# A change to a kernel

A Trainium2 kernel in raw Bass. Each change is traced through the code before it is run; then its result is given, and at the end why.

## The inputs

From the reference program:

~~~python
kernel_name = 'mk_xattn_ffn_d1_seqx_r4_7105f7'
~~~

The reference program's inputs, by name, type and shape:

~~~text
x: float32 [8, 512, 256]
ctx_1024: float32 [8, 64, 256]
L0_xattn_W_q: float32 [256, 1024]
L0_xattn_W_k: float32 [256, 64]
L0_xattn_W_v: float32 [256, 64]
L0_xattn_W_o: float32 [1024, 256]
L0_ffn_in_proj_w: float32 [4, 768, 256]
L0_ffn_in_proj_b: float32 [4, 768]
L0_ffn_out_proj_w: float32 [4, 256, 256]
L0_ffn_out_proj_b: float32 [4, 256]
L0_ffn_ln1_w: float32 [4, 256]
L0_ffn_ln1_b: float32 [4, 256]
L0_ffn_lin1_w: float32 [4, 1024, 256]
L0_ffn_lin1_b: float32 [4, 1024]
L0_ffn_lin2_w: float32 [4, 256, 1024]
L0_ffn_lin2_b: float32 [4, 256]
L0_ffn_ln2_w: float32 [4, 256]
L0_ffn_ln2_b: float32 [4, 256]
L0_ffn_gate_w: float32 [4, 256]
L0_ffn_gate_b: float32 [4]
~~~

## The kernel

This version passes the check below. Parts that the changes do not touch are left out, as marked.

~~~python
from contextlib import ExitStack
import concourse.bass as bass
from concourse import mybir
ALU = mybir.AluOpType
ACT = mybir.ActivationFunctionType
X = mybir.AxisListType.X
F32 = mybir.dt.float32
F32R = mybir.dt.float32r
I32 = mybir.dt.int32
P = 128
B, S, D = 8, 512, 256
T = S // P
C = D // P
SC = 64
H = 16
DK = 64
HD = D // H
E = 4
TOPK = 2
PAIRS = B * TOPK
F = 1024
M = F // P
# ... lines 23 to 28 stand in the diff
            return ctx.enter_context(nc.sbuf_tensor(name, shape, dt))
        def sem(name):
            return ctx.enter_context(nc.semaphore(name))
        bank = [ctx.enter_context(nc.psum_tensor(f"a_bank{n}", [P, 512], F32)) for n in range(6, 8)]
        score_banks = [ctx.enter_context(nc.psum_tensor(f"a_scores{n}", [P, H * SC], F32)) for n in range(2)]
        attnT_bank = ctx.enter_context(nc.psum_tensor("a_attnT", [P, M, P], F32))
        turn_bank, out_bank = bank
        ident, colsum = keep["ident"], keep["colsum"]
        ctxT = sb("ctxT", [P, C, B * SC])
        Wk = sb("Wk", [P, C, DK])
        Wv = sb("Wv", [P, C, DK])
        WqT = sb("WqT", [DK, H, D])
        Wo = sb("Wo", [DK, H, D])
        kT = sb("kT", [DK, B * SC])
        vT = sb("vT", [DK, B, SC])
        vT_b = sb("vT_b", [DK, SC])
        G = sb("G", [P, C, H, B, SC])
        VW = sb("VW", [P, M, D])
        xt = sb("xt", [P, T, D])
        xn = sb("xn", [P, 2, D])
        xnT = sb("xnT", [P, 2, C, P])
        attn = sb("attn", [P, 2, H * SC])
        attnT = sb("attnT", [P, M, P])
# ... lines 52 to 63 stand in the diff
        rz = sb("rz", [P, 2, H])
        consts_in = sem("a_consts_in")
        x_in = [sem(f"a_x_in{t}") for t in range(T)]
        kv_mm, kv_sb = sem("a_kv_mm"), sem("a_kv_sb")
        g_mm, g_sb = sem("a_g_mm"), sem("a_g_sb")
        vTb_ready = sem("a_vTb_ready")
        vw_mm, vw_sb = sem("a_vw_mm"), sem("a_vw_sb")
        xn_ready, xnT_mm, xnT_sb = sem("a_xn_ready"), sem("a_xnT_mm"), sem("a_xnT_sb")
        scores_mm = sem("a_scores_mm")
        mask_set = sem("a_mask_set")
        shifted, exped = sem("a_shifted"), sem("a_exped")
        rz_ready, attn_ready = sem("a_rz_ready"), sem("a_attn_ready")
        attnT_mm, attnT_sb = sem("a_attnT_mm"), sem("a_attnT_sb")
# ... lines 77 to 116 stand in the diff
            for n, w in enumerate((Wk, Wv)):
                for c in range(C):
                    last = pe.matmul(bank[n][0:DK, :], w[:, c, :], ctxT[:, c, :], start=(c == 0), stop=(c == C - 1))
                last.then_inc(kv_mm, 1)
            pe.wait_ge(kv_sb, 2)
            for n in range(C * H):
                c, h = divmod(n, H)
                if n >= 2:
                    pe.wait_ge(g_sb, n - 1)
# ... lines 126 to 190 stand in the diff
            act.mul(kT[:], bank[0][0:DK, :], float(DK) ** -0.5).then_inc(kv_sb, 1)
            act.wait_ge(kv_mm, 2)
            act.copy(vT[:].rearrange("p b s -> p (b s)"), bank[1][0:DK, :]).then_inc(kv_sb, 1)
            act.wait_ge(kv_sb, 2)
            for n in range(0, C * H):
# ... lines 196 to 232 stand in the diff
            pool.memset(seen[:], 1.0).then_inc(half_set, 1)
            pool.memset(hidden[:], 0.0).then_inc(half_set, 1)
            pool.wait_ge(half_set, 3)
            pool.affine_select(out=seen[:], in_=seen[:], compare_op=ALU.is_ge, fill=0.0, base=0,
# ... lines 237 to 330 stand in the diff
            return ctx.enter_context(nc.sbuf_tensor(name, shape, dt))
        logits_ps = ctx.enter_context(nc.psum_tensor("logits_ps", [B, E], F32))
        colsum, index, weight = keep["colsum"], keep["index"], keep["weight"]
        gwT, gb = sb("gwT", [P, C, E]), sb("gb", [B, E])
        before, number = sb("before", [B, E, E]), sb("number", [B, TOPK, E])
        slot_no = sb("slot_no", [B, TOPK, E])
        logit, prob, mx, total = sb("logit", [B, E]), sb("prob", [B, E]), sb("g_mx", [B, 1]), sb("g_total", [B, 1])
        wins, ties = sb("wins", [B, E, E]), sb("ties", [B, E, E])
        rank, chosen = sb("rank", [B, E]), sb("chosen", [B, TOPK, E])
        idx_f, idx_i, wts = sb("idx_f", [B, TOPK]), sb("idx_i", [B, TOPK], I32), sb("wts", [B, TOPK])
        loaded = ctx.enter_context(nc.semaphore("g_loaded"))
        logits_mm = ctx.enter_context(nc.semaphore("g_logits_mm"))
        step_done = ctx.enter_context(nc.semaphore("g_step_done"))
        exped = ctx.enter_context(nc.semaphore("g_exped"))
        stored = ctx.enter_context(nc.semaphore("g_stored"))
        PRE_EXP, ALL = 4, 18
        block = ctx.enter_context(nc.Block())
        @block.sync
        def _(sp):
            sp.dma_start(gwT[:], dram["gate_wT"].rearrange("(c p) e -> p c e", p=P)).then_inc(loaded, DMA)
            for dst, src in ((gb, dram["gate_b"]), (before, dram["before"]), (number, dram["number"]),
                             (slot_no, dram["slot_no"])):
                sp.dma_start(dst[:], src).then_inc(loaded, DMA)
            sp.wait_ge(step_done, ALL)
            sp.dma_start(index_dram.rearrange("(b k) -> b k", k=TOPK), idx_i[:]).then_inc(stored, DMA)
            sp.dma_start(weight_dram.rearrange("(b k) -> b k", k=TOPK), wts[:]).then_inc(stored, DMA)
            sp.wait_ge(stored, 2 * DMA)
            sp.dma_start(index[:], index_dram.unsqueeze(0)).then_inc(loaded, DMA)
            sp.dma_start(weight[:], weight_dram.unsqueeze(0).to_broadcast([P, PAIRS])).then_inc(loaded, DMA)
            sp.wait_ge(loaded, 7 * DMA)
        @block.tensor
        def _(pe):
            pe.wait_ge(loaded, 5 * DMA)
            for c in range(C):
                last = pe.matmul(logits_ps[:], colsum[:, c, :], gwT[:, c, :], start=(c == 0), stop=(c == C - 1))
            last.then_inc(logits_mm, 1)
        @block.scalar
        def _(act):
            act.wait_ge(step_done, PRE_EXP)
            act.activation(prob[:], prob[:], ACT.Exp).then_inc(exped, 1)
        @block.vector
        def _(dve):
            n = [0]
            def step(ins):
                n[0] += 1
                ins.then_inc(step_done, 1)
                dve.wait_ge(step_done, n[0])
            def over_f(a):
                return a[:].unsqueeze(1).to_broadcast([B, E, E])
            def over_e(a):
                return a[:].unsqueeze(2).to_broadcast([B, E, E])
            def over_k(a):
                return a[:].unsqueeze(1).to_broadcast([B, TOPK, E])
            dve.wait_ge(loaded, 5 * DMA)
            dve.wait_ge(logits_mm, 1)
            step(dve.tensor_scalar(logit[:], logits_ps[:], 1.0 / S, None, ALU.mult))
            step(dve.tensor_tensor(logit[:], logit[:], gb[:], ALU.add))
            step(dve.tensor_reduce(mx[:], logit[:], X, ALU.max))
            step(dve.tensor_scalar(prob[:], logit[:], mx[:], None, ALU.subtract))
            assert n[0] == PRE_EXP
            step(dve.tensor_tensor(wins[:], over_f(logit), over_e(logit), ALU.is_gt))
            step(dve.tensor_tensor(ties[:], over_f(logit), over_e(logit), ALU.is_equal))
            step(dve.tensor_tensor(ties[:], ties[:], before[:], ALU.mult))
            step(dve.tensor_tensor(wins[:], wins[:], ties[:], ALU.add))
            step(dve.tensor_reduce(rank[:], wins[:], X, ALU.add))
            step(dve.tensor_tensor(chosen[:], over_k(rank), slot_no[:], ALU.is_equal))
            step(dve.tensor_tensor(number[:], chosen[:], number[:], ALU.mult))
            step(dve.tensor_reduce(idx_f[:], number[:], X, ALU.add))
            step(dve.tensor_copy(idx_i[:], idx_f[:]))
            dve.wait_ge(exped, 1)
            step(dve.tensor_reduce(total[:], prob[:], X, ALU.add))
            step(dve.reciprocal(total[:], total[:]))
            step(dve.tensor_scalar(prob[:], prob[:], total[:], None, ALU.mult))
            step(dve.tensor_tensor(chosen[:], chosen[:], over_k(prob), ALU.mult))
            step(dve.tensor_reduce(wts[:], chosen[:], X, ALU.add))
            assert n[0] == ALL
HG = 4
GROUPS = H // HG
PT = H // 2
KQ = 3 * HD
SHIFT_ROW = KQ
KC = S // P
STEPS = GROUPS * KC * 2
LEAD = 11
RING = 4
SLOTS = 28
QK, V, PROJ, TURN_Y, HID, FF = 0, 4, 8, 12, 16, 24
# ... lines 418 to 426 stand in the diff
        before = 0 if i < 0 else 4
    elif isinstance(i, int) and i == PAIRS:
        before, n = before - PROJ // 2, n - PROJ
    elif isinstance(i, int) and i == PAIRS - 1:
        n = n - PROJ
    return before + (n // 2 + 1)
def stage_b(nc, dram, x2_dram, x2T_dram, qk_dram, z_dram, out, keep):
    with ExitStack() as ctx:
        def sb(name, shape, dt=F32):
            return ctx.enter_context(nc.sbuf_tensor(name, shape, dt))
        def ps(name, shape):
            return ctx.enter_context(nc.psum_tensor(name, shape, F32))
        def sem(name):
            return ctx.enter_context(nc.semaphore("b_" + name))
        st_banks, max_banks = ps("b_st", [P, 2, 512]), ps("b_max", [P, 2, 512])
        o_bank, turn_bank = ps("b_o", [P, 512]), ps("b_turn", [P, 512])
        shared = [ps("b_shared0", [P, 512]), ps("b_shared1", [P, 512])]
        ident, index, weight = keep["ident"], keep["index"], keep["weight"]
        w_qkv = sb("w_qkv", [P, C, 3 * D])
        w_out = sb("w_out", [P, GROUPS, D])
        w_1 = sb("w_1", [P, C, F])
        w_2 = sb("w_2", [P, M, D])
        b_qk, b_hid = sb("b_qk", [P, 4]), sb("b_hid", [P, M])
        b_v = sb("b_v", [P, D])
        rows = sb("rows", [P, 5, D])
        x2T = sb("x2T_b", [P, C, S])
        x2 = sb("x2_b", [P, T, D])
        acc = sb("acc", [P, T, D])
        qk32 = sb("qk32", [P, 2, S])
        qk_parts = sb("qk_parts", [P, 4, 2, S], F32R)
        q_stack = sb("q_stack", [P, PT, S], F32R)
        k_stack = sb("k_stack", [P, PT, S], F32R)
        v_aug = sb("v_aug", [P, TOPK, KC, H, 2 * HD])
        neg_max = sb("neg_max", [P, GROUPS, T, HG])
        shift = sb("shift", [HG, S], F32R)
        prob = sb("prob_b", [P, RING, 2, S])
        o_raw = sb("o_raw", [P, GROUPS, S])
        z_turned = sb("z_turned", [P, H * S // P])
        rz_turned = sb("rz_turned", [P, H * S // P])
        rz = sb("rz_b", [P, GROUPS, S])
# ... lines 467 to 471 left out
        hidden = sb("hidden_b", [P, M, S])
        stats, mv, rstd = sb("stats_b", [P, 6]), sb("mv_b", [P, 2]), sb("rstd_b", [P, 1])
        var_eps, minus_half = sb("var_eps_b", [P, 1]), sb("minus_half_b", [P, 1])
        spare, spare_pool = sb("spare_b", [P, 1]), sb("spare_pool", [P, 4])
# ... lines 476 to 492 left out
        half_set, var_ready, rstd_ready = sem("half_set"), sem("var_ready"), sem("rstd_ready")
        dve_step = sem("dve_step")
        block = ctx.enter_context(nc.Block())
        def in_order(pair_iteration):
            def run(eng):
                pair_iteration(0, 0, PAIRS)
                pair_iteration(1, 1, PAIRS - 1)
                with eng.Fori(1, B - 1) as batch:
                    pair_iteration(batch * TOPK, 2, 4)
                    pair_iteration(batch * TOPK + 1, 3, 3)
                pair_iteration(PAIRS - 2, 2, 2)
                pair_iteration(PAIRS - 1, 3, 1)
            return run
        @block.sync
        def _(sp):
# ... lines 508 to 511 left out
            def load_qkv(n, e, even):
                sp.dma_start(w_qkv[:], whole(dram["w_qkv"], e).rearrange("o p c n -> p (o c) n")).then_inc(qkv_in, DMA)
                sp.dma_start(b_qk[:], whole(dram["b_qk"], e).rearrange("o p n -> p (o n)")).then_inc(qkv_in, DMA)
                sp.dma_start(b_v[:], whole(dram["b_v"], e).to_broadcast([P, D])).then_inc(qkv_in, DMA)
                if even:
                    sp.dma_start(x2T[:], x2T_dram[bass.ds(n // TOPK, 1)].rearrange("o p c n -> p (o c) n")).then_inc(x2T_in, DMA)
            def load_w_out(e):
                for j in range(HG):
                    sp.dma_start(w_out[32 * j:32 * j + HD, :, :],
                                 whole(dram["w_out"], e)[:, j].rearrange("o p g n -> p (o g) n")).then_inc(w_out_in, DMA)
                sp.dma_start(w_out[HD:HD + 1, 0, :], whole(dram["b_out"], e)).then_inc(w_out_in, DMA)
            def load_w_1(e):
                sp.dma_start(w_1[:], whole(dram["w_1"], e).rearrange("o p c n -> p (o c) n")).then_inc(w_1_in, DMA)
                sp.dma_start(b_hid[:], whole(dram["b_hid"], e).rearrange("o p n -> p (o n)")).then_inc(w_1_in, DMA)
            def load_w_2(e):
                sp.dma_start(rows[:], whole(dram["rows"], e).to_broadcast([P, 5, D])).then_inc(w_2_in, DMA)
                sp.dma_start(w_2[:], whole(dram["w_2"], e).rearrange("o p m n -> p (o m) n")).then_inc(w_2_in, DMA)
            def load_x2(n):
                sp.dma_start(x2[:], x2_dram[bass.ds(n // TOPK, 1)].rearrange("o (t p) d -> p (o t) d", p=P)).then_inc(x2_in, DMA)
            def load_sums(n):
                sp.dma_start(acc[:], out[bass.ds(n // TOPK, 1)].rearrange("o (t p) d -> p (o t) d", p=P)).then_inc(acc_in, DMA)
# ... lines 533 to 537 left out
            def stacks_back(n, half):
                for u in range(4):
                    wait(sp, qk_out[u], n * DMA + DMA)
                    odd = u % 2
                    stack, order = (q_stack, (0, 0, 1)) if u < 2 else (k_stack, (0, 1, 0))
                    for block_no, part in enumerate(order):
                        row = 64 * odd + HD * block_no
                        sp.dma_start(stack[row:row + HD, 4 * half:4 * half + 4, :].bitcast(F32),
                                     qk_dram[u, 64 * half:64 * half + 64, part, :].rearrange(
                                         "(m p) n -> p m n", p=HD)).then_inc(stacks_in[half], DMA)
            def shift_rows(n, g):
                wait(sp, shift_sb, n * GROUPS + (g + 1))
                for j in range(HG):
                    row = 64 * (j % 2) + SHIFT_ROW
                    sp.dma_start(q_stack[row:row + 1, 2 * g + j // 2, :].bitcast(F32),
                                 shift[j:j + 1, :].bitcast(F32)).then_inc(shift_in, DMA)
            def store_sums(n):
                sp.dma_start(out[bass.ds(n // TOPK, 1)].rearrange("o (t p) d -> p (o t) d", p=P), acc[:]).then_inc(stored, DMA)
            first, second = expert_of(0), expert_of(1)
# ... lines 557 to 565 left out
            def iteration(i, before, left):
# ... lines 567 to 572 left out
                if before:
                    wait(sp, st_mm, i * STEPS)
# ... lines 575 to 599 left out
                if left > 1:
                    wait(sp, st_mm, i * STEPS + STEPS // 2)
# ... lines 602 to 610 left out
            for t in range(T):
                wait(sp, acc_ready, (PAIRS - 1) * T + (t + 1))
                sp.dma_start(out[B - 1, t * P:(t + 1) * P, :], acc[:, t, :]).then_inc(stored, DMA)
            sp.wait_ge(stored, (B - 1 + T) * DMA)
        @block.tensor
        def _(pe):
# ... lines 617 to 619 left out
            def stack_rows(h, extra):
                first = 64 * (h % 2)
                return slice(first, first + KQ + extra)
            def qk_tile(i, u, even):
# ... lines 624 to 628 left out
                for c in range(C):
                    last = pe.matmul(bank[:], w_qkv[:, c, u * P:(u + 1) * P], x2T[:, c, :], start=(c == 0), stop=(c == C - 1))
                last.then_inc(slot_mm[u % 2], 1)
            def v_tile(i, t):
                bank = slot(i, V + t)
                for c in range(C):
                    last = pe.matmul(bank[:, 0:D], x2T[:, c, t * P:(t + 1) * P], w_qkv[:, c, 2 * D:3 * D],
                                     start=(c == 0), stop=(c == C - 1))
                last.then_inc(slot_mm[t % 2], 1)
            def maxima(i, s):
                n, m = (i, s) if s < STEPS else (i + 1, s - STEPS)
                g, qc, j = m // 8, m % 8 // 2, 2 * (m % 2)
                if m % (STEPS // 2) == 0:
                    wait(pe, stacks_in[m // (STEPS // 2)], n * (12 * DMA) + 12 * DMA)
                wait(pe, max_done, n * STEPS + m)
                for k in range(2):
                    h = HG * g + j + k
                    last = pe.matmul(max_banks[:, k, :], q_stack[stack_rows(h, 0), h // 2, qc * P:(qc + 1) * P],
                                     k_stack[stack_rows(h, 0), h // 2, :], start=True, stop=True)
                last.then_inc(max_mm, 1)
            def turn_maxima(n, g):
                wait(pe, max_done, n * STEPS + 8 * (g + 1))
                wait(pe, shift_sb, n * GROUPS + g)
                for qc in range(T):
                    last = pe.transpose(turn_bank[0:HG, qc * P:(qc + 1) * P], neg_max[:, g, qc, :], ident[:])
                last.then_inc(turn_mm, 1)
            def scores(i, s):
                g, kc, half = s // 8, s % 8 // 2, s % 2
                if s % 8 == 0:
                    wait(pe, shift_in, i * (H * DMA) + (g + 1) * (HG * DMA))
                wait(pe, prob_ready, i * STEPS + s)
                for k in range(2):
                    h = HG * g + 2 * half + k
                    last = pe.matmul(st_banks[:, k, :], k_stack[stack_rows(h, 1), h // 2, kc * P:(kc + 1) * P],
                                     q_stack[stack_rows(h, 1), h // 2, :], start=True, stop=True)
                last.then_inc(st_mm, 1)
            def times_v(i, s, odd):
                g, kc = s // 8, s % 8 // 2
                wait(pe, prob_ready, i * STEPS + (s + 1))
# ... lines 668 to 672 left out
                for j in range(HG):
                    last = pe.matmul(o_bank[32 * j:32 * j + 32, :], v_aug[:, odd, kc, HG * g + j, :],
                                     prob[:, (s - 1 + j // 2) % RING, j % 2, :], start=(kc == 0), stop=(kc == KC - 1))
                last.then_inc(pv_mm, 1)
            def project(i, t):
# ... lines 678 to 681 left out
                for g in range(GROUPS):
                    last = pe.matmul(bank[:, 0:D], o_norm[:, g, t * P:(t + 1) * P], w_out[:, g, :],
                                     start=(g == 0), stop=(g == GROUPS - 1))
                last.then_inc(slot_mm[t % 2], 1)
            def turn_y(i, t):
                wait(pe, y1_ready, (i - 1) * T + (t + 1))
                bank = slot(i, TURN_Y + t)
                for c in range(C):
                    last = pe.transpose(bank[:, c * P:(c + 1) * P], y1[:, t, c * P:(c + 1) * P], ident[:])
                last.then_inc(slot_mm[t % 2], 1)
            def hidden_chunk(i, m):
# ... lines 693 to 697 left out
                for c in range(C):
                    last = pe.matmul(bank[:], w_1[:, c, m * P:(m + 1) * P], y1T[:, c, :], start=(c == 0), stop=(c == C - 1))
                last.then_inc(slot_mm[m % 2], 1)
            def feed_forward(i, t, half):
# ... lines 702 to 706 left out
                for m in range(4 * half, 4 * half + 4):
                    last = pe.matmul(bank[:, 0:D], hidden[:, m, t * P:(t + 1) * P], w_2[:, m, :],
# ... lines 709 to 802 left out
        def _(pool):
# ... lines 804 to 813 left out
            def inverse_root(n, k):
                wait(pool, var_ready, n * (2 * T) + (k + 1))
                pool.tensor_tensor(rstd[:], var_eps[:], minus_half[:], ALU.pow).then_inc(rstd_ready, 1)
# ... lines 817 to 834 left out
            def norms(n):
# ... lines 836 to 867 left out
        def _(dve):
# ... lines 869 to 874 left out
            def step(n, ins):
                own[0] += 1
                ins.then_inc(dve_step, 1)
                wait(dve, dve_step, n * OWN + own[0])
# ... lines 879 to 899 left out
            def norm_begin(n, k, rt, w):
                step(n, dve.bn_stats(stats[:], rt))
                dve.memset(spare[:], 0.0)
                step(n, dve.bn_aggr(mv[:], stats[:]))
                dve.tensor_scalar(var_eps[:], mv[:, 1:2], EPS, None, ALU.add).then_inc(var_ready, 1)
                step(n, dve.scalar_tensor_tensor(out=rt, in0=rt, scalar=mv[:, 0:1], in1=rows[:, w, :],
                                                 op0=ALU.subtract, op1=ALU.mult))
            def norm_end(n, k, dst, rt, b):
                wait(dve, rstd_ready, n * (2 * T) + (k + 1))
                return dve.scalar_tensor_tensor(out=dst, in0=rt, scalar=rstd[:], in1=rows[:, b, :],
                                                op0=ALU.mult, op1=ALU.add)
# ... lines 911 to 937 left out
            def of_last_pair(i, s, before):
# ... lines 939 to 954 left out
                if AT_FF + 1 <= s < AT_FF + 1 + 2 * T:
                    t, half = divmod(s - AT_FF - 1, 2)
# ... lines 957 to 981 left out
def build(nc, dram, out):
    x2_dram = nc.dram_tensor("x2_scratch", (B, S, D), F32, kind="Internal").ap()
    x2T_dram = nc.dram_tensor("x2T_scratch", (B, P, C, S), F32, kind="Internal").ap()
# ... lines 985 to 988 left out
    with ExitStack() as ctx:
        keep = {name: ctx.enter_context(nc.sbuf_tensor(name, shape, dt)) for name, shape, dt in (
# ... lines 991 to 1030 left out
    dram = {n[3:]: nc.dram_tensor(n, a.shape, mybir.dt.from_np(a.dtype), kind="ExternalInput").ap()
            for n, a in arrays.items()}
# ... lines 1033 to 1036 left out
~~~

## The check

Each version is built for the chip and then run in the instruction-level simulator with its race detector on. The run must end, and the outputs must be finite and agree with the reference within bounds. A version can fail by a data race, a semaphore race, a deadlock, NaN or inf, wrong values, a read of memory that it has not written, or a refusal by the build. The simulator fills memory that was never written with NaN and refuses most reads of bytes that still belong to an earlier tile. The race detector takes semaphore waits and drains, with what follows from them, as order. Queue order serves between TensorE's matmuls and transposes, except in the row-tile case below; on another engine it does not order a compute instruction's write after an earlier compute instruction's read, whatever the distance. It also counts as data races, when nothing orders them, two engines on one PSUM bank and 32-partition quadrant, reads included; two matmuls from different row tiles of one tiling mode into one bank and quadrant; and two Pool instructions in which different Q7 cores both read or both write the same 16 partitions, the cores being counted from each operand's start partition. A wait on an engine's compute instruction covers its earlier compute instructions. Most reads of SBUF or PSUM bytes last written under another tensor's name are refused, padding included.

## Change 1, to the kernel above

~~~diff
--- before.py
+++ after.py
@@ -23,6 +23,9 @@
 EPS = 1e-5
 NEG = -1e9
 DMA = 16
+def wait(eng, sem, value):
+    if not (isinstance(value, int) and value <= 0):
+        eng.wait_ge(sem, value)
 def stage_a(nc, dram, x2_dram, x2T_dram, out, keep):
     with ExitStack() as ctx:
         def sb(name, shape, dt=F32):
@@ -52,12 +55,12 @@
         x1 = sb("x1", [P, T, D])
         x2 = sb("x2", [P, T, D])
         x2T = sb("x2T_a", [P, C, S])
-        stats = sb("stats_a", [P, 6])
-        mv = sb("mv_a", [P, 2])
-        rstd = sb("rstd_a", [P, 1])
+        stats = [sb("stats_x", [P, 6]), sb("stats_1", [P, 6])]
+        mv = [sb("mv_x", [P, 2]), sb("mv_1", [P, 2])]
+        var_eps = [sb("var_eps_x", [P, 1]), sb("var_eps_1", [P, 1])]
+        rstd = [sb("rstd_x", [P, 1]), sb("rstd_1", [P, 1])]
         spare = sb("spare_a", [P, 1])
         seen, hidden = sb("seen", [P, SC]), sb("hidden_a", [P, SC])
-        var_eps = sb("var_eps_a", [P, 1])
         minus_half = sb("minus_half_a", [P, 1])
         mx = sb("mx", [P, H])
         total = sb("total", [P, H])
@@ -77,40 +80,59 @@
         out_mm, x1_ready, x2_ready = sem("a_out_mm"), sem("a_x1_ready"), sem("a_x2_ready")
         x2T_mm, x2T_sb = sem("a_x2T_mm"), sem("a_x2T_sb")
         colsum_done = sem("a_colsum_done")
-        tiles_stored, x2T_stored = sem("a_tiles_stored"), sem("a_x2T_stored")
-        half_set, var_ready, rstd_ready = sem("a_half_set"), sem("a_var_ready"), sem("a_rstd_ready")
+        tile_stored = [sem(f"a_tile_stored{t}") for t in range(T)]
+        x2T_stored, half_set = sem("a_x2T_stored"), sem("a_half_set")
+        var_ready = [sem("a_var_x_ready"), sem("a_var_1_ready")]
+        rstd_ready = [sem("a_rstd_x_ready"), sem("a_rstd_1_ready")]
         dve_step = sem("a_dve_step")
         block = ctx.enter_context(nc.Block())
+        def in_order(eng, steps):
+            steps(0, True, False)
+            with eng.Fori(1, B - 1) as b:
+                steps(b, False, False)
+            steps(B - 1, False, True)
+        def behind(first, t, n):
+            return t >= n or not first
         @block.sync
         def _(sp):
-            sp.sem_inc(tiles_stored, DMA)
-            sp.sem_inc(x2T_stored, DMA)
+            for t in range(T):
+                sp.sem_inc(tile_stored[t], DMA)
+            for t in range(2):
+                sp.dma_start(xt[:, t, :], dram["x"][0, t * P:(t + 1) * P, :]).then_inc(x_in[t], DMA)
             for dst, src in ((ctxT, dram["ctxT"].rearrange("(c p) n -> p c n", p=P)),
                              (Wk, dram["Wk"].rearrange("(c p) n -> p c n", p=P)),
                              (Wv, dram["Wv"].rearrange("(c p) n -> p c n", p=P)),
-                             (WqT, dram["WqT"]), (Wo, dram["Wo"]), (ident, dram["ident"])):
+                             (WqT, dram["WqT"]), (ident, dram["ident"]), (Wo, dram["Wo"])):
                 sp.dma_start(dst[:], src).then_inc(consts_in, DMA)
+            for t in range(2, T):
+                sp.dma_start(xt[:, t, :], dram["x"][0, t * P:(t + 1) * P, :]).then_inc(x_in[t], DMA)
+            def store_tile(bm, t, n, prefetch):
+                rows = slice(t * P, (t + 1) * P)
+                wait(sp, x2_ready, n + 1)
+                sp.dma_start(out[bass.ds(bm, 1), rows, :].rearrange("o p d -> p (o d)"),
+                             x1[:, t, :]).then_inc(tile_stored[t], DMA)
+                sp.dma_start(x2_dram[bass.ds(bm, 1), rows, :].rearrange("o p d -> p (o d)"),
+                             x2[:, t, :]).then_inc(tile_stored[t], DMA)
+                if prefetch:
+                    sp.dma_start(xt[:, t, :], dram["x"][bass.ds(bm + 1, 1), rows, :].rearrange(
+                        "o p d -> p (o d)")).then_inc(x_in[t], DMA)
+            def store_x2T(bm):
+                wait(sp, x2T_sb, bm * T + T)
+                sp.dma_start(x2T_dram[bass.ds(bm, 1), :, :, :].rearrange("o p c n -> p (o c) n"),
+                             x2T[:]).then_inc(x2T_stored, DMA)
+            def steps(b, first, last):
+                for t in range(T):
+                    if behind(first, t, 2):
+                        store_tile(b if t >= 2 else b - 1, (t - 2) % T, b * T + t - 2, not (last and t >= 2))
+                    if t == 1 and not first:
+                        store_x2T(b - 1)
+            in_order(sp, steps)
+            for t in (2, 3):
+                store_tile(B - 1, t, (B - 1) * T + t, False)
+            store_x2T(B - 1)
             for t in range(T):
-                sp.dma_start(xt[:, t, :], dram["x"][0, t * P:(t + 1) * P, :]).then_inc(x_in[t], DMA)
-            def finish_batch(b, prefetch):
-                for t in range(T):
-                    rows = slice(t * P, (t + 1) * P)
-                    sp.wait_ge(x2_ready, b * T + (t + 1))
-                    sp.dma_start(out[bass.ds(b, 1), rows, :].rearrange("o p d -> p (o d)"),
-                                 x1[:, t, :]).then_inc(tiles_stored, DMA)
-                    sp.dma_start(x2_dram[bass.ds(b, 1), rows, :].rearrange("o p d -> p (o d)"),
-                                 x2[:, t, :]).then_inc(tiles_stored, DMA)
-                    if prefetch:
-                        sp.dma_start(xt[:, t, :], dram["x"][bass.ds(b + 1, 1), rows, :].rearrange(
-                            "o p d -> p (o d)")).then_inc(x_in[t], DMA)
-                sp.wait_ge(x2T_sb, b * T + T)
-                sp.dma_start(x2T_dram[bass.ds(b, 1), :, :, :].rearrange("o p c n -> p (o c) n"),
-                             x2T[:]).then_inc(x2T_stored, DMA)
-            with sp.Fori(0, B - 1) as b:
-                finish_batch(b, True)
-            finish_batch(B - 1, False)
-            sp.wait_ge(tiles_stored, B * T * 2 * DMA + DMA)
-            sp.wait_ge(x2T_stored, B * DMA + DMA)
+                sp.wait_ge(tile_stored[t], B * 2 * DMA + DMA)
+            sp.wait_ge(x2T_stored, B * DMA)
         @block.tensor
         def _(pe):
             pe.wait_ge(consts_in, 6 * DMA)
@@ -126,65 +148,72 @@
                 pe.matmul(bank[n % 2][:], WqT[:, h, c * P:(c + 1) * P], kT[:], start=True,
                           stop=True).then_inc(g_mm, 1)
             pe.wait_ge(g_sb, C * H)
-            with pe.Fori(0, B) as b:
-                tile0 = b * T
-                def turn_xn(t):
-                    pe.wait_ge(xn_ready, tile0 + (t + 1))
-                    if t >= 1:
-                        pe.wait_ge(xnT_sb, tile0 + t)
+            def turn_xn(t, n):
+                wait(pe, xn_ready, n + 1)
+                wait(pe, xnT_sb, n)
+                for c in range(C):
+                    last = pe.transpose(turn_bank[:, c * P:(c + 1) * P], xn[:, t % 2, c * P:(c + 1) * P], ident[:])
+                last.then_inc(xnT_mm, 1)
+            def scores(b, t, n):
+                wait(pe, xnT_sb, n + 1)
+                if t == 1:
+                    wait(pe, vw_sb, b * 4 + 4)
+                else:
+                    wait(pe, shifted, n - 1)
+                for half in range(2):
                     for c in range(C):
-                        last = pe.transpose(turn_bank[:, c * P:(c + 1) * P], xn[:, t % 2, c * P:(c + 1) * P], ident[:])
-                    last.then_inc(xnT_mm, 1)
-                def scores(t):
-                    pe.wait_ge(xnT_sb, tile0 + (t + 1))
-                    if t >= 2:
-                        pe.wait_ge(shifted, tile0 + (t - 1))
-                    else:
-                        pe.wait_ge(vw_sb, b * 4 + 2 * (t + 1))
-                    for half in range(2):
-                        for c in range(C):
-                            last = pe.matmul(score_banks[t % 2][:, half * 512:(half + 1) * 512], xnT[:, t % 2, c, :],
-                                             G[:, c, half * 8:half * 8 + 8, bass.ds(b, 1), :].rearrange("p h o s -> p h (o s)"),
-                                             start=(c == 0), stop=(c == C - 1))
-                    last.then_inc(scores_mm, 1)
-                def attend(t):
-                    pe.wait_ge(attn_ready, tile0 + (t + 1))
-                    if t >= 1:
-                        pe.wait_ge(attnT_sb, tile0 + t)
-                    for m in range(M):
-                        last = pe.transpose(attnT_bank[:, m, :], attn[:, t % 2, m * P:(m + 1) * P], ident[:])
-                    last.then_inc(attnT_mm, 1)
-                    pe.wait_ge(attnT_sb, tile0 + (t + 1))
-                    if t >= 1:
-                        pe.wait_ge(x1_ready, tile0 + t)
-                    for m in range(M):
-                        last = pe.matmul(out_bank[:, 0:D], attnT[:, m, :], VW[:, m, :], start=(m == 0), stop=(m == M - 1))
-                    last.then_inc(out_mm, 1)
-                def turn_x2(t):
-                    pe.wait_ge(x2_ready, tile0 + (t + 1))
-                    if t == 0:
-                        pe.wait_ge(xnT_sb, tile0 + T)
-                    else:
-                        pe.wait_ge(x2T_sb, tile0 + t)
-                    for c in range(C):
-                        last = pe.transpose(turn_bank[:, c * P:(c + 1) * P], x2[:, t, c * P:(c + 1) * P], ident[:])
-                    last.then_inc(x2T_mm, 1)
-                pe.wait_ge(vTb_ready, b + 1)
-                turn_xn(0)
+                        last = pe.matmul(score_banks[t % 2][:, half * 512:(half + 1) * 512], xnT[:, t % 2, c, :],
+                                         G[:, c, half * 8:half * 8 + 8, bass.ds(b, 1), :].rearrange("p h o s -> p h (o s)"),
+                                         start=(c == 0), stop=(c == C - 1))
+                last.then_inc(scores_mm, 1)
+            def turn_attn(t, n):
+                wait(pe, attn_ready, n + 1)
+                wait(pe, attnT_sb, n)
+                for m in range(M):
+                    last = pe.transpose(attnT_bank[:, m, :], attn[:, t % 2, m * P:(m + 1) * P], ident[:])
+                last.then_inc(attnT_mm, 1)
+            def attend(n):
+                wait(pe, attnT_sb, n + 1)
+                wait(pe, x1_ready, n)
+                for m in range(M):
+                    last = pe.matmul(out_bank[:, 0:D], attnT[:, m, :], VW[:, m, :], start=(m == 0), stop=(m == M - 1))
+                last.then_inc(out_mm, 1)
+            def values(b):
+                wait(pe, vTb_ready, b + 1)
+                wait(pe, shifted, b * T)
                 for k in range(4):
+                    if k >= 2:
+                        wait(pe, vw_sb, b * 4 + (k - 1))
                     for odd in range(2):
-                        last = pe.matmul(score_banks[k // 2][64 * odd:64 * odd + SC, 512 * (k % 2):512 * (k % 2) + 512], vT_b[:],
+                        last = pe.matmul(score_banks[1][64 * odd:64 * odd + SC, 512 * (k % 2):512 * (k % 2) + 512], vT_b[:],
                                          Wo[:, 4 * k + odd:4 * k + odd + 3:2, :], start=True, stop=True)
                     last.then_inc(vw_mm, 1)
-                for t in range(T + 2):
-                    if t < T:
-                        scores(t)
-                    if t + 1 < T:
-                        turn_xn(t + 1)
-                    if 1 <= t <= T:
-                        attend(t - 1)
-                    if t >= 2:
-                        turn_x2(t - 2)
+            def turn_x2(t, n):
+                wait(pe, x2_ready, n + 1)
+                wait(pe, x2T_sb, n)
+                for c in range(C):
+                    last = pe.transpose(turn_bank[:, D + c * P:D + (c + 1) * P], x2[:, t, c * P:(c + 1) * P], ident[:])
+                last.then_inc(x2T_mm, 1)
+            def steps(b, first, last):
+                for t in range(T):
+                    n = b * T + t
+                    scores(b, t, n)
+                    if behind(first, t, 1):
+                        turn_attn((t - 1) % T, n - 1)
+                    if not (last and t == T - 1):
+                        turn_xn((t + 1) % T, n + 1)
+                    if behind(first, t, 1):
+                        attend(n - 1)
+                    if t == 0:
+                        values(b)
+                    if behind(first, t, 2):
+                        turn_x2((t - 2) % T, n - 2)
+            turn_xn(0, 0)
+            in_order(pe, steps)
+            turn_attn(T - 1, B * T - 1)
+            attend(B * T - 1)
+            turn_x2(T - 2, B * T - 2)
+            turn_x2(T - 1, B * T - 1)
         @block.scalar
         def _(act):
             act.wait_ge(kv_mm, 1)
@@ -196,37 +225,45 @@
                 c, h = divmod(n, H)
                 act.wait_ge(g_mm, n + 1)
                 act.copy(G[:, c, h, :, :].rearrange("p b s -> p (b s)"), bank[n % 2][:]).then_inc(g_sb, 1)
-            with act.Fori(0, B) as b:
-                tile0 = b * T
-                def take_xnT(t):
-                    act.wait_ge(xnT_mm, tile0 + (t + 1))
-                    if t >= 2:
-                        act.wait_ge(scores_mm, tile0 + (t - 1))
-                    act.copy(xnT[:, t % 2, :, :].rearrange("p c n -> p (c n)"), turn_bank[:, 0:D]).then_inc(xnT_sb, 1)
-                act.copy(vT_b[:], vT[:, bass.ds(b, 1), :].rearrange("p o s -> p (o s)")).then_inc(vTb_ready, 1)
-                take_xnT(0)
-                for k in range(4):
-                    act.wait_ge(vw_mm, b * 4 + (k + 1))
-                    act.copy(VW[:, 2 * k:2 * k + 2, :].rearrange("p m d -> p (m d)"),
-                             score_banks[k // 2][:, 512 * (k % 2):512 * (k % 2) + 512]).then_inc(vw_sb, 1)
-                for t in range(T + 2):
-                    if t + 1 < T:
-                        take_xnT(t + 1)
-                    if t < T:
-                        act.wait_ge(shifted, tile0 + (t + 1))
-                        act.activation(attn[:, t % 2, :], attn[:, t % 2, :], ACT.Exp).then_inc(exped, 1)
-                    if 1 <= t <= T:
-                        act.wait_ge(attnT_mm, tile0 + t)
-                        if t >= 2:
-                            act.wait_ge(out_mm, tile0 + (t - 1))
-                        act.copy(attnT[:].rearrange("p m n -> p (m n)"),
-                                 attnT_bank[:].rearrange("p m n -> p (m n)")).then_inc(attnT_sb, 1)
-                    if t >= 2:
-                        act.wait_ge(x2T_mm, tile0 + (t - 1))
-                        if t == 2:
-                            act.wait_ge(x2T_stored, b * DMA + DMA)
-                        act.copy(x2T[:, :, (t - 2) * P:(t - 1) * P],
-                                 turn_bank[:, 0:D].rearrange("p (c n) -> p c n", c=C)).then_inc(x2T_sb, 1)
+            def take_xnT(t, n):
+                wait(act, xnT_mm, n + 1)
+                wait(act, scores_mm, n - 1)
+                act.copy(xnT[:, t % 2, :, :].rearrange("p c n -> p (c n)"), turn_bank[:, 0:D]).then_inc(xnT_sb, 1)
+            def take_attnT(n):
+                wait(act, attnT_mm, n + 1)
+                act.copy(attnT[:].rearrange("p m n -> p (m n)"),
+                         attnT_bank[:].rearrange("p m n -> p (m n)")).then_inc(attnT_sb, 1)
+            def take_x2T(t, n, bm):
+                wait(act, x2T_mm, n + 1)
+                if t == 0:
+                    wait(act, x2T_stored, bm * DMA)
+                    wait(act, colsum_done, bm)
+                act.copy(x2T[:, :, t * P:(t + 1) * P],
+                         turn_bank[:, D:2 * D].rearrange("p (c n) -> p c n", c=C)).then_inc(x2T_sb, 1)
+            def steps(b, first, last):
+                for t in range(T):
+                    n = b * T + t
+                    if t == 0:
+                        act.copy(vT_b[:], vT[:, bass.ds(b, 1), :].rearrange("p o s -> p (o s)")).then_inc(vTb_ready, 1)
+                    if behind(first, t, 1):
+                        take_attnT(n - 1)
+                    if not (last and t == T - 1):
+                        take_xnT((t + 1) % T, n + 1)
+                    wait(act, shifted, n + 1)
+                    act.activation(attn[:, t % 2, :], attn[:, t % 2, :], ACT.Exp).then_inc(exped, 1)
+                    if t == 0:
+                        wait(act, out_mm, n)
+                        for k in range(4):
+                            wait(act, vw_mm, b * 4 + (k + 1))
+                            act.copy(VW[:, 2 * k:2 * k + 2, :].rearrange("p m d -> p (m d)"),
+                                     score_banks[1][:, 512 * (k % 2):512 * (k % 2) + 512]).then_inc(vw_sb, 1)
+                    if behind(first, t, 2):
+                        take_x2T((t - 2) % T, n - 2, b)
+            take_xnT(0, 0)
+            in_order(act, steps)
+            take_attnT(B * T - 1)
+            take_x2T(T - 2, B * T - 2, B - 1)
+            take_x2T(T - 1, B * T - 1, B - 1)
         @block.gpsimd
         def _(pool):
             pool.memset(minus_half[:], -0.5).then_inc(half_set, 1)
@@ -237,94 +274,109 @@
                                pattern=[[-1, SC]], channel_multiplier=1).then_inc(mask_set, 1)
             pool.affine_select(out=hidden[:], in_=hidden[:], compare_op=ALU.is_ge, fill=NEG, base=0,
                                pattern=[[-1, SC]], channel_multiplier=1).then_inc(mask_set, 1)
-            with pool.Fori(0, B) as b:
-                tile0 = b * T
-                norms = [0]
-                def inverse_root():
-                    norms[0] += 1
-                    pool.wait_ge(var_ready, b * (2 * T) + norms[0])
-                    pool.tensor_tensor(rstd[:], var_eps[:], minus_half[:], ALU.pow).then_inc(rstd_ready, 1)
-                inverse_root()
-                for t in range(T + 2):
-                    if t + 1 < T:
-                        inverse_root()
-                    if t >= 2:
-                        inverse_root()
-                    if t >= T:
-                        continue
-                    pool.wait_ge(rz_ready, tile0 + (t + 1))
+            def inverse_root(k, n):
+                wait(pool, var_ready[k], n + 1)
+                pool.tensor_tensor(rstd[k][:], var_eps[k][:], minus_half[:], ALU.pow).then_inc(rstd_ready[k], 1)
+            def steps(b, first, last):
+                for t in range(T):
+                    n = b * T + t
+                    if not (last and t == T - 1):
+                        inverse_root(0, n + 1)
+                    if behind(first, t, 2):
+                        inverse_root(1, n - 2)
+                    wait(pool, rz_ready, n + 1)
                     a = attn[:, t % 2, :].rearrange("p (h s) -> p h s", h=H)
                     pool.tensor_tensor(a, a, rz[:, t % 2, :].unsqueeze(2).to_broadcast([P, H, SC]),
                                        ALU.mult).then_inc(attn_ready, 1)
-        STEPS = T * 6 + 2
+            inverse_root(0, 0)
+            in_order(pool, steps)
+            inverse_root(1, B * T - 2)
+            inverse_root(1, B * T - 1)
         @block.vector
         def _(dve):
             dve.wait_ge(mask_set, 2)
             dve.memset(spare[:], 0.0)
-            with dve.Fori(0, B) as b:
-                tile0 = b * T
-                steps, norms = [0], [0]
-                def step(ins):
-                    steps[0] += 1
-                    ins.then_inc(dve_step, 1)
-                    dve.wait_ge(dve_step, b * STEPS + steps[0])
-                def normalise(dst, src, ready):
-                    step(dve.bn_stats(stats[:], src))
-                    dve.memset(spare[:], 0.0)
-                    step(dve.bn_aggr(mv[:], stats[:]))
-                    dve.tensor_scalar(var_eps[:], mv[:, 1:2], EPS, None, ALU.add).then_inc(var_ready, 1)
-                    norms[0] += 1
-                    dve.wait_ge(rstd_ready, b * (2 * T) + norms[0])
-                    dve.tensor_scalar(dst, src, mv[:, 0:1], rstd[:], ALU.subtract, ALU.mult).then_inc(ready, 1)
-                def norm_x(t):
-                    dve.wait_ge(x_in[t], b * DMA + DMA)
-                    if t >= 2:
-                        dve.wait_ge(xnT_mm, tile0 + (t - 1))
-                    normalise(xn[:, t % 2, :], xt[:, t, :], xn_ready)
-                    dve.wait_ge(xn_ready, tile0 + (t + 1))
-                def shift(t):
-                    a = attn[:, t % 2, :].rearrange("p (h s) -> p h s", h=H)
-                    dve.wait_ge(scores_mm, tile0 + (t + 1))
-                    if t == 0:
-                        step(dve.tensor_tensor(a, score_banks[0][:].rearrange("p (h s) -> p h s", h=H),
-                                               seen[:].unsqueeze(1).to_broadcast([P, H, SC]), ALU.mult))
-                        step(dve.tensor_tensor(a, a, hidden[:].unsqueeze(1).to_broadcast([P, H, SC]), ALU.add))
-                        src = a
-                    else:
-                        src = score_banks[t % 2][:].rearrange("p (h s) -> p h s", h=H)
-                        if t >= 2:
-                            dve.wait_ge(attnT_mm, tile0 + (t - 1))
-                    step(dve.tensor_reduce(mx[:], src, X, ALU.max))
-                    dve.tensor_tensor(a, src, mx[:].unsqueeze(2).to_broadcast([P, H, SC]),
-                                      ALU.subtract).then_inc(shifted, 1)
-                def sums(t):
-                    dve.wait_ge(exped, tile0 + (t + 1))
-                    step(dve.tensor_reduce(total[:], attn[:, t % 2, :].rearrange("p (h s) -> p h s", h=H), X, ALU.add))
-                    if t >= 2:
-                        dve.wait_ge(attn_ready, tile0 + (t - 1))
-                    dve.reciprocal(rz[:, t % 2, :], total[:]).then_inc(rz_ready, 1)
-                    dve.wait_ge(rz_ready, tile0 + (t + 1))
-                def finish(t):
-                    dve.wait_ge(out_mm, tile0 + (t + 1))
-                    if t == 0:
-                        dve.wait_ge(tiles_stored, b * (T * 2 * DMA) + DMA)
-                    dve.tensor_tensor(x1[:, t, :], out_bank[:, 0:D], xt[:, t, :], ALU.add).then_inc(x1_ready, 1)
-                    dve.wait_ge(x1_ready, tile0 + (t + 1))
-                    normalise(x2[:, t, :], x1[:, t, :], x2_ready)
-                    dve.wait_ge(x2_ready, tile0 + (t + 1))
-                norm_x(0)
-                for t in range(T + 2):
-                    if t + 1 < T:
-                        norm_x(t + 1)
-                    if t < T:
-                        shift(t)
-                    if t >= 2:
-                        finish(t - 2)
-                    if t < T:
-                        sums(t)
-                dve.wait_ge(x2T_sb, tile0 + T)
-                dve.tensor_reduce(colsum[:, :, bass.ds(b, 1)], x2T[:], X, ALU.add).then_inc(colsum_done, 1)
-                assert steps[0] == STEPS
+            count, start = [0], [0]
+            def step(ins):
+                count[0] += 1
+                ins.then_inc(dve_step, 1)
+                dve.wait_ge(dve_step, start[0] + count[0])
+            def norm_begin(k, src):
+                step(dve.bn_stats(stats[k][:], src))
+                dve.memset(spare[:], 0.0)
+                step(dve.bn_aggr(mv[k][:], stats[k][:]))
+                dve.tensor_scalar(var_eps[k][:], mv[k][:, 1:2], EPS, None, ALU.add).then_inc(var_ready[k], 1)
+            def norm_end(k, n, dst, src, ready):
+                wait(dve, rstd_ready[k], n + 1)
+                dve.tensor_scalar(dst, src, mv[k][:, 0:1], rstd[k][:], ALU.subtract, ALU.mult).then_inc(ready, 1)
+                wait(dve, ready, n + 1)
+            def norm_x_begin(t, bn):
+                wait(dve, x_in[t], bn * DMA + DMA)
+                norm_begin(0, xt[:, t, :])
+            def norm_x_end(t, n):
+                wait(dve, xnT_mm, n - 1)
+                norm_end(0, n, xn[:, t % 2, :], xt[:, t, :], xn_ready)
+            def largest(t, n):
+                a = attn[:, t % 2, :].rearrange("p (h s) -> p h s", h=H)
+                wait(dve, scores_mm, n + 1)
+                wait(dve, attnT_mm, n - 1)
+                src = score_banks[t % 2][:].rearrange("p (h s) -> p h s", h=H)
+                if t == 0:
+                    step(dve.tensor_tensor(a, src, seen[:].unsqueeze(1).to_broadcast([P, H, SC]), ALU.mult))
+                    step(dve.tensor_tensor(a, a, hidden[:].unsqueeze(1).to_broadcast([P, H, SC]), ALU.add))
+                    src = a
+                step(dve.tensor_reduce(mx[:], src, X, ALU.max))
+                return a, src
+            def shift(a, src):
+                dve.tensor_tensor(a, src, mx[:].unsqueeze(2).to_broadcast([P, H, SC]), ALU.subtract).then_inc(shifted, 1)
+            def sums(t, n):
+                wait(dve, exped, n + 1)
+                step(dve.tensor_reduce(total[:], attn[:, t % 2, :].rearrange("p (h s) -> p h s", h=H), X, ALU.add))
+                wait(dve, attn_ready, n - 1)
+                dve.reciprocal(rz[:, t % 2, :], total[:]).then_inc(rz_ready, 1)
+                wait(dve, rz_ready, n + 1)
+            def finish_begin(t, n, bm):
+                wait(dve, out_mm, n + 1)
+                wait(dve, tile_stored[t], bm * (2 * DMA) + DMA)
+                dve.tensor_tensor(x1[:, t, :], out_bank[:, 0:D], xt[:, t, :], ALU.add).then_inc(x1_ready, 1)
+                wait(dve, x1_ready, n + 1)
+                norm_begin(1, x1[:, t, :])
+            def finish_end(t, n):
+                norm_end(1, n, x2[:, t, :], x1[:, t, :], x2_ready)
+            def column_sums(bm):
+                wait(dve, x2T_sb, bm * T + T)
+                dve.tensor_reduce(colsum[:, :, bass.ds(bm, 1)], x2T[:], X, ALU.add).then_inc(colsum_done, 1)
+            def steps(b, first, last):
+                if not (first or last):
+                    outside = start[0] + count[0]
+                    start[0], count[0] = outside + (b - 1) * LOOP_STEPS, 0
+                for t in range(T):
+                    n = b * T + t
+                    ahead = not (last and t == T - 1)
+                    if ahead:
+                        norm_x_begin((t + 1) % T, b if t + 1 < T else b + 1)
+                    a, src = largest(t, n)
+                    shift(a, src)
+                    if ahead:
+                        norm_x_end((t + 1) % T, n + 1)
+                    if behind(first, t, 2):
+                        finish_begin((t - 2) % T, n - 2, b if t >= 2 else b - 1)
+                    sums(t, n)
+                    if behind(first, t, 2):
+                        finish_end((t - 2) % T, n - 2)
+                    if t == 1 and not first:
+                        column_sums(b - 1)
+                if not (first or last):
+                    assert count[0] == LOOP_STEPS
+                    start[0], count[0] = outside + (B - 2) * LOOP_STEPS, 0
+            LOOP_STEPS = T * 6 + 2
+            norm_x_begin(0, 0)
+            norm_x_end(0, 0)
+            in_order(dve, steps)
+            for t in (T - 2, T - 1):
+                finish_begin(t, (B - 1) * T + t, B - 1)
+                finish_end(t, (B - 1) * T + t)
+            column_sums(B - 1)
 def gate(nc, dram, index_dram, weight_dram, keep):
     with ExitStack() as ctx:
         def sb(name, shape, dt=F32):
@@ -418,9 +470,6 @@
 AT_QK, AT_V, AT_PROJ, AT_TURN_Y, AT_HID, AT_FF = 1, 5, 8, 11, 15, 23
 AT_SUMS = 2
 AT_TURN = 5
-def wait(eng, sem, value):
-    if not (isinstance(value, int) and value <= 0):
-        eng.wait_ge(sem, value)
 def slot_count(i, n):
     before = 4 + 4 + (i - 1) * (SLOTS // 2)
     if isinstance(i, int) and i <= 0:
~~~

### Trace

1. The diff, hunk by hunk.
   - `wait` moves above `stage_a`; it skips a wait whose value is an int at or below 0.
   - `stats`, `mv`, `var_eps` and `rstd` become pairs: index 0 for x, index 1 for x1.
   - `tile_stored[t]` replaces `tiles_stored`; `var_ready` and `rstd_ready` become pairs. The initial `sem_inc` on `x2T_stored` goes. `in_order` runs batch 0, a loop over 1..6, then batch 7.
   - SP: loads are reordered; `store_tile` trails by two tiles and prefetches x.
   - TensorE: `turn_xn`, `scores`, `turn_attn`, `attend`, `values` and `turn_x2` are pipelined across batches. `values` uses only `score_banks[1]`. `turn_x2` moves to columns D:2D of `turn_bank`.
   - ScalarE: `take_xnT`, `take_attnT`, Exp, the VW copies and `take_x2T` (from columns D:2D).
   - Pool: `inverse_root(k, n)` with two chains.
   - VectorE: norms are split into begin and end; `LOOP_STEPS` sets the semaphore base.
   - The old definition of `wait` is removed.

2. `dve_step` counts. Each t adds 2 (`norm_x_begin`), 1 (`largest`), 1 (`sums`) and 2 (`finish_begin`), with 2 more at t=0: 4·6+2 = 26 = `T * 6 + 2`. The prologue gives 2 and batch 0 gives 8+6+4+4 = 22, so `outside` = 24. Batch 1 starts at 24, batch 6 at 154, and after the loop `start` is 24+6·26 = 180. The counts agree. `LOOP_STEPS` is assigned before `in_order(dve, steps)` runs, so the closure finds it.

3. Store semaphores. `tile_stored[t]` starts at 16 and gains 32 per batch. `wait(dve, tile_stored[t], bm * (2 * DMA) + DMA)` asks 16 for batch 0 and 48 for batch 1, each the full total issued by then, so no partial DMA fill can meet it. The last wait is 8·32+16 = 272, which matches. `x2T_stored` now starts at 0; `bm * DMA` is skipped for batch 0, asks 16 for batch 1, and ends at `B * DMA`. These close.

4. Prefetch. Batch 0 stores tiles 0 and 1 at t=2,3 and loads x[1]. Batch 1 at t=0,1 stores tiles 2 and 3 of batch 0 and loads x[1] for them. Batch 7 at t=0,1 still loads x[7], and at t=2,3 prefetches nothing. `norm_x_begin` for tile 2 of batch b runs at t=1, after the prefetch gated by `x2_ready` from t=0, so it is reachable. The overwritten `xt` tile was last read before that `x2_ready`.

5. Do the engines deadlock? In step n, VectorE needs `scores(n)`; TensorE then needs `attn_ready` of n-1, supplied by Pool in step n-1. `attend(n-1)` needs `x1_ready` n-1, from `finish_begin(n-2)`, which needs `out_mm` n-1 from the previous TensorE step. `sums(n)` needs Exp(n), behind `take_xnT(n+1)`, behind `turn_xn(n+1)`, whose `xn_ready` comes earlier on VectorE. At t=0 the VW copies need `values(b)`, which needs `vTb_ready`, incremented first in that ScalarE step. ScalarE's `x2T_stored` wait at t=2 needs SP's `store_x2T(b-1)` from t=1. No cycle appears.

6. `score_banks[1]` and VW. `wait(pe, shifted, b * T)` frees the bank from tile 3 of the batch before. k=2 waits for one copy and k=3 for two, which are exactly the earlier users of each half. `scores` at t=1 waits `b * 4 + 4`. VW is overwritten after `wait(act, out_mm, n)`, i.e. after the last `attend` of the previous batch. These close.

7. SBUF reuse. `xn` waits on `xnT_mm`, `xnT` on `scores_mm`, and `attnT` on `attnT_mm` n+1, which covers the earlier `attend` on TensorE. `mx` is rewritten only after an `xn_ready` or `x1_ready` wait that covers `shift`. `rz` waits on `attn_ready`. The paired `mv` and `rstd` are freed by `wait(dve, ready, n + 1)` in `norm_end`. Every new statistics buffer is written before it is read.

8. `turn_bank`, first direction: can `turn_x2(n-2)` write columns 256:512 while `take_xnT(n+1)` reads 0:256? Different columns of one bank and quadrant still collide according to the Trainium skill's page on PSUM, and the check counts this. `turn_x2` waits for `x2_ready` n-1. On VectorE `finish_end(n-2)` follows `sums(n)`, which has `wait(dve, exped, n + 1)`, and Exp(n) follows `take_xnT(n+1)` on ScalarE. A wait on Exp covers the copy before it. This direction is ordered by `exped`.

9. `turn_bank`, other direction: can `turn_xn` write columns 0:256 while `take_x2T` reads 256:512? Numbers for batch 0:
   - ScalarE in step 2: `take_attnT(1)`, `take_xnT(3)`, Exp(2), then `take_x2T(0)`, which reads `turn_bank[:, D:2 * D]` and increments `x2T_sb` to 1.
   - TensorE ends step 2 with `turn_x2(0)`, and in step 3 runs `scores(3)`, `turn_attn(2)`, `turn_xn(4)`.
   - `turn_xn(4)` has `wait(pe, xn_ready, n + 1)` = 5 and `wait(pe, xnT_sb, n)` = 4. `xnT_sb` 4 is `take_xnT(3)`, before `take_x2T(0)` on ScalarE.

10. Does an indirect path supply the order?
    - `scores(3)` waits `xnT_sb` 4 and `shifted` 2: both too early.
    - `turn_attn(2)` waits `attn_ready` 3 and `attnT_sb` 2. The first goes through Pool and `rz_ready` 3 back to Exp(2), still before `take_x2T(0)`; the second is `take_attnT(1)`, also earlier.
    - `xn_ready` 5 comes from VectorE in step 3: `x_in[0]` for batch 1 (issued after `x2_ready` 1), `scores_mm` 4, `attnT_mm` 2, `xnT_mm` 3, and `rstd_ready[0]`. None comes from `take_x2T(0)`. The newest ScalarE work VectorE has waited on is Exp(2); `exped` 4 is waited for only afterwards, in `sums(3)`.
    - Pool in step 3 begins with `inverse_root(0, 4)`; its earlier waits in the steps depend on VectorE only.
    - The next TensorE wait that would cover it is in `attend(2)`: `attnT_sb` 3 from `take_attnT(2)`, which follows `take_x2T(0)`. It comes after `turn_xn(4)` in program order.

    `turn_xn(4)` and `take_x2T(0)` are therefore unordered on the same bank and all four quadrants, a TensorE write against a ScalarE read.

11. Does it repeat? At n with t=0 in a middle batch, `scores` at t=1 waits `vw_sb` `b * 4 + 4`, but the VW copies precede `take_x2T` in that ScalarE step, so they do not cover it. After t=1, `column_sums(b-1)` waits for all of the old batch's `x2T_sb` before the next `xn_ready`, so that crossing alone is ordered. Splitting the columns avoids overlapping bytes but not the shared bank, and `turn_xn` has no `x2T_sb` wait.

12. Weighing. Counts, stores, prefetch, score banks and SBUF reuse close, and no deadlock is seen. The fault met first is the missing order between `take_x2T(0)` and `turn_xn(4)` on `turn_bank`. It does not depend on timing for a detector that takes semaphore waits and drains, with what follows from them, as order, though the values could well come out right. The forecast is a data race in the form of a PSUM bank conflict.

Verdict before the run: it fails with a data race (chance of passing: 6 in 100).

### Result

The version failed with a data race.

~~~text
PsumBankConflict: PSUM bank conflict (core 0): PE WRITE(a_bank6) and the earlier Activation READ(a_bank6) both use PSUM bank 0, partitions 0-31, and nothing orders them: the earlier instruction is Activation instruction #49 and engine PE is only synchronized with Activation instructions through #48.
Prior Instruction I-839 : ACT TensorCopy wait:S[a_x2T_mm]>=1 out=[dt.float32@x2T_a_set:[[1024, 128], [512, 2], [1, 128]]] in=[dt.float32@a_bank6_set+256:[[512, 128], [1, 256]]]  update:S[a_x2T_sb]++1
Current Instruction I-353 :  PE Matmult wait:S[a_xnT_sb]>=4 out=[dt.float32@a_bank6_set:[[512, 128], [1, 128]]] in=[dt.float32@ident_set:[[128, 128], [1, 128]], dt.float32@xn_set:[[512, 128], [1, 128]]] start_tensor_calc=True stop_tensor_calc=True is_transpose=True tile_size=(128, 128) tile_position=(0, 0) 
~~~

## Trying a fix

Steps 9 and 10 found this: ACT #49 is `take_x2T(0)`, reading `a_bank6_set+256`; I-353 is `turn_xn(4)`, with PE synchronized only through #48. The repair must make `turn_xn(n)` await the copy of `turn_x2(n-4)`, hence `x2T_sb` at `n - 3`, at every crossing.

~~~diff
--- before.py
+++ after.py
@@ -152,4 +152,5 @@
                 wait(pe, xn_ready, n + 1)
                 wait(pe, xnT_sb, n)
+                wait(pe, x2T_sb, n - 3)
                 for c in range(C):
                     last = pe.transpose(turn_bank[:, c * P:(c + 1) * P], xn[:, t % 2, c * P:(c + 1) * P], ident[:])
~~~

For `turn_xn(4)` the new wait asks `x2T_sb` 1, which `take_x2T(0)` supplies. Generally the awaited copy belongs to the preceding ScalarE step, and its `colsum_done` and `x2T_stored` needs arise no later than t=1, so no cycle is seen. The values for n up to 3 are skipped. `exped` orders the opposite direction. The remaining risk is a second race in the pipelined stage that this one hid, which the recount did not find. Chance of passing: 88 in 100.

The patched version passed the check.

The run confirms that the added wait removes the reported conflict and that no other fault shows; the patched version was not run on a chip. The patch cures the fault. It gives up only the overlap of `turn_xn(n)` with the copy of tile n-4, and where `column_sums` already orders the pair it adds nothing. A wait on `x2T_sb` in `norm_x_end`, before `xn_ready`, would also serve.

## Why change 1 failed

By the check, two engines on one PSUM bank and quadrant need an order. Before the change, each batch's `turn_xn` calls preceded its first `turn_x2`, and VectorE awaited `x2T_sb` before the next batch's `xn_ready`.

On a chip the Trainium skill's PSUM page says a TensorE write overlapping a ScalarE read of one bank and quadrant raises `PSUM_COLLISION`, mostly with wrong data in the read. Harm is real if they overlap; no chip was run.

The trace in hindsight. Steps 9 and 10 decided it: they name the exact pair, and Exp(2) as the newest ScalarE work covered. The failing run settles the pair of step 9. Of step 11's crossings, the one from t=0 to t=1 is unordered by the code but not run to a message, and the one after t=1 is ordered by `column_sums`, as the step says. Step 8's closure through `exped` holds in the code. The trace named no second fault, and the patched version showed none.

To carry over. When a pipelining change lets two engines alternate in one PSUM bank and 32-partition quadrant, check that waits order their accesses in both directions, directly or through other engines, since separate columns do not separate the bank.
